# A change to a kernel

A Trainium2 kernel in raw Bass. Each change is traced through the code before it is run; then its result is given, and at the end why.

## The inputs

From the reference program:

~~~python
kernel_name = 'mk_early_fusion_d1_tok_img768_r4_4321bd'
~~~

The reference program's inputs, by name, type and shape:

~~~text
x: float32 [4, 3, 64, 64]
txt: float32 [4, 128, 192]
L0_tok_conv_w: float32 [192, 3, 4, 4]
L0_tok_conv_b: float32 [192]
L0_tok_k_w: float32 [96, 192]
L0_tok_k_b: float32 [96]
L0_tok_v_w: float32 [96, 192]
L0_tok_v_b: float32 [96]
L0_tok_q_w: float32 [96, 192]
L0_tok_q_b: float32 [96]
L0_tok_proj_w: float32 [192, 96]
L0_tok_proj_b: float32 [192]
L0_attn_Wqkv: float32 [192, 576]
L0_attn_bqkv: float32 [576]
L0_attn_Wb1: float32 [192, 128]
L0_attn_Wb2: float32 [128, 60]
L0_attn_temperature: float32 [1]
L0_attn_Wproj: float32 [192, 192]
L0_attn_bproj: float32 [192]
L0_attn_ln_w: float32 [192]
L0_attn_ln_b: float32 [192]
L0_attn_mn_w: float32 [16]
L0_attn_mn_b: float32 [16]
L0_ffn_router_w: float32 [8, 192]
L0_ffn_w1: float32 [8, 512, 192]
L0_ffn_w2: float32 [8, 192, 512]
~~~

## The kernel

This version passes the check below. Parts that the changes do not touch are left out, as marked.

~~~python
from contextlib import ExitStack
from math import log, prod
import concourse.bass as bass
from concourse import mybir
ALU = mybir.AluOpType
ACT = mybir.ActivationFunctionType
F32 = mybir.dt.float32
F16 = mybir.dt.float16
I32 = mybir.dt.int32
U32 = mybir.dt.uint32
AX_X = mybir.AxisListType.X
P = 128
B = 4
NI = 256
D = 192
DC = D // 2
KD = 96
NP1 = 3 * 4 * 4 + 1
CT = 3
T = B * CT
IT = NI // P
H = 12
DH = D // H
SLOT = 4 * DH
HG = P // SLOT
G = H // HG
GB = G // 2
VS = 64.0
FS = 16.0
VE = DH + 1
R = 128
E = 8
FI = 512
MC = FI // P
NS = T * 2 + E - 1
NSP = NS + 1
LEAD = 7
STEP = 8
LAG = 2
assert (NS - LEAD) % STEP == 0
WIN = STEP + LAG
WINDOWS = [0] + list(range(LEAD - LAG, NS - LAG, STEP))
assert WIN * 3 < 32 and LEAD <= WIN
NTOK = T * P
WS = 256.0
# ... lines 46 to 49 left out
XW = W2L + MC * D
STG = 2048
EPS = 1e-5
PI = 3.141592653589793
RSQRT_MAGIC = float(0x5F3759DF)
NO_TOKEN = 100000.0
SUM_SHARED = (2,)
SUM_ORDER = (0, 1, 3) + SUM_SHARED
assert sorted(SUM_ORDER) == list(range(B))
def build(nc, A, x2_dram, y_dram, out):
    with ExitStack() as ctx:
        def sb(name, shape, dt=F32):
            return ctx.enter_context(nc.sbuf_tensor(name, shape, dt))
        def sem(name):
            return ctx.enter_context(nc.semaphore(name))
        bank = [ctx.enter_context(nc.psum_tensor(f"bank{i}", [P, 512], F32)) for i in range(8)]
        def parts_of(name, *shapes):
# ... lines 67 to 76 left out
            assert at_ <= max_words[name]
            return views
        places = {}
        max_words = {"first_place": 2 * CT * D, "second_place": 2 * CT * D, "fourth_place": 2 * D, "third_place": 2 * (D + 2 * D + 3 * R + D)}
        wtok, btok, pjt = parts_of("first_place", (DC, 2, 3 * KD), (1, 3 * KD), (KD, D))
        (o,) = parts_of("first_place", (P, 2, CT * H * DH))
        o = o.rearrange("p b (h e) -> p b h e", e=DH)
        (bias_half,) = parts_of("first_place", (1, 3 * D))
        bias_half = bias_half.bitcast(F16).rearrange("p (v n) -> p v n", v=2)
        bq, pr = parts_of("second_place", (1, 3 * D), (P, T, 4 * H))
        (x2,) = parts_of("second_place", (P, 2, CT * D))
        x2 = x2.rearrange("p b (c d) -> p b c d", d=D)
        xn, eb, th, g1, g1T, xs = parts_of("third_place", (P, 2, D), (P, 2, 2 * D), (P, 2, R), (P, 2, R), (P, 2, P), (P, 2 * D))
        xs = xs.bitcast(F16).rearrange("p (b n) -> p b n", b=2)
        osq, x2T, keep, ls, ex, pb, tmp, selsum, tot, inc, sel2 = parts_of(
            "third_place", (P, CT * H, DH), (DC, CT, 2 * P), (P, E, T), (P, T, E), (P, T, E), (P, T, E), (P, T, E), (P, T, E), (P, E, T), (P, E, T), (P, 2 * T * E))
        sel2 = sel2.rearrange("p (k t e) -> p k t e", k=2, e=E)
        x2T = x2T.rearrange("p b (c n) -> p b c n", n=P)
        wv, pjb = parts_of("fourth_place", (NP1, D), (1, D))
        (passed,) = parts_of("fourth_place", (1, NSP, E))
        ident = sb("ident", [P, P])
        ident16 = sb("ident16", [P, P], F16)
        causal = sb("causal", [P, P])
        before = sb("before", [P, P])
        ones = sb("ones", [P, P])
        ones16 = sb("ones16", [1, P], F16)
        headmask = sb("headmask", [P, G, HG, VE])
        ln_fs = sb("ln_fs", [P, 1])
        qkT = sb("qkT", [P, 2, G * P])
        qT, kT = (qkT[:, i, :].bitcast(F16).rearrange("p (b n) -> p b n", b=2) for i in range(2))
        xp1 = qkT[:].rearrange("p a n -> p (a n)")[0:NP1, 0:B * NI]
        early = sb("early", [P, 2 * STG])
        stage = early[:].rearrange("p (b n) -> p b n", b=2)
        atm = sb("atm", [P, HG, G, P])
        cwb = sb("cwb", [DC, 2, NP1])
        unit = sb("unit", [1, NP1])
        axt = sb("axt", [KD, 3, NP1])
        mt = sb("mt", [NP1, NP1])
        at_half = sb("at_half", [P, 2, HG, G, P], F16)
        wq = at_half[:].rearrange("p v i g l -> p (v i g l)").bitcast(F32)[:, 0:2 * (3 * D + R)].rearrange("p (c n) -> p c n", c=2)
        gsb = atm[:].rearrange("p i g l -> p (i g l)")[0:NP1, 0:B * NI]
        prob = early[:, 0:2 * IT * NI].rearrange("p (b n m) -> p b n m", b=2, n=IT)
        probT = early[:, 2 * IT * NI:4 * IT * NI].rearrange("p (b n m) -> p b n m", b=2, n=IT)
        vs = early[:, 4 * IT * NI:4 * IT * NI + B * IT * D].rearrange("p (t d) -> p t d", d=D)
        nmax = sb("nmax", [P, B * IT])
        nbias = sb("nbias", [P, B * IT])
        rsum = sb("rsum", [P, B * IT])
        rinv = sb("rinv", [P, B * IT])
        h = sb("h", [P, T, D])
        w_half = sb("w_half", [P, 2, 2, 3 * D + R], F16)
        lnw = sb("lnw", [P, 2])
        lnb = sb("lnb", [P, 2])
        wb2 = sb("wb2", [R, 4 * H])
        wp = sb("wp", [DC + 1, 2, D])
        mnw = sb("mnw", [DC, 1])
        mnb = sb("mnb", [DC, 1])
        bp = sb("bp", [DC + 1, D])
        temp = sb("temp", [P, 1])
        htemp = sb("htemp", [P, 1])
        stat = sb("stat", [P, T, 6])
        mv = sb("mv", [P, T, 2])
        nwt = sb("nwt", [P, 6, CT * H])
        r1 = sb("r1", [P, T])
        r12 = sb("r12", [P, T])
        nmr = sb("nmr", [P, T])
        sh = sb("sh", [P, T])
        xT = sb("xT", [P, 2, 3, P], F16)
        qk = sb("qk", [P, T, 2 * H, 4, DH], F16)
        ga = sb("ga", [P, T, 2 * H])
        gb = sb("gb", [P, T, 2 * H])
        gc = sb("gc", [P, T, H])
        gd = sb("gd", [P, T, H])
        gate1 = sb("gate1", [P, T, H])
        v32 = sb("v32", [P, T * H, DH])
        vg = sb("vg", [P, T * H, 2, VE], F16)
        state = sb("state", [P, G * HG * VE])
        st_half = sb("st_half", [P, 2, 2, G * HG * VE], F16)
        rden = sb("rden", [P, 2, H])
        osum = sb("osum", [P, CT * H])
# ... lines 156 to 174 left out
        at = [0]
        def carve(words):
            at[0] += words
            return late[:, at[0] - words:at[0]]
        cola = carve(T * P).bitcast(F16).rearrange("p (n c) -> p n c", c=P)
        cole = carve(2 * T * NSP).rearrange("p (n c) -> p n c", c=NSP)
# ... lines 181 to 214 left out
        s_step = sem("step")
        s_ones_ready = sem("ones_ready")
        s_g_mm = sem("g_mm")
        s_g_ready = sem("g_ready")
        s_vp_mm = sem("vp_mm")
        s_vp_ready = sem("vp_ready")
        s_score_mm = sem("score_mm")
        s_nbias_ready = sem("nbias_ready")
        s_prob_ready = sem("prob_ready")
        s_rinv_ready = sem("rinv_ready")
        s_pT_mm = sem("pT_mm")
        s_pT_ready = sem("pT_ready")
        s_himg_mm = sem("himg_mm")
        s_himg_ready = sem("himg_ready")
        s_wqhigh_ready = sem("wqhigh_ready")
        s_wqlow_ready = sem("wqlow_ready")
        s_xn_ready = sem("xn_ready")
        s_xhigh_ready = sem("xhigh_ready")
        s_xlow_ready = sem("xlow_ready")
        s_xT_mm = sem("xT_mm")
        s_xT_ready = sem("xT_ready")
        s_qk_mm = sem("qk_mm")
        s_vb_mm = sem("vb_mm")
        s_exp_ready = sem("exp_ready")
        s_f32_ready = sem("f32_ready")
        s_fhigh_ready = sem("fhigh_ready")
        s_feat_ready = sem("feat_ready")
        s_tanh_ready = sem("tanh_ready")
        s_v_ready = sem("v_ready")
# ... lines 244 to 286 left out
        s_iota_ready = sem("iota_ready")
# ... lines 288 to 319 left out
        PT = T - CT
# ... lines 321 to 328 left out
        def staged(n, rows=P):
            kind, e0 = jobs[n]
            width, low_rows, high, low = parts[kind]
            ne = STG // width
            return (stage[0:rows, n % 2, 0:ne * width].rearrange("p (e c) -> p e c", c=width),
                    by_expert[0:rows, e0:e0 + ne, high:high + width], by_expert[0:rows, e0:e0 + ne, low:low + width])
        def twice(t, n):
            return eb[:, t % 2, n * D:(n + 1) * D].rearrange("p (h e) -> p h e", e=DH).unsqueeze(2).broadcast_to([P, H, 2, DH])
        def half_of(t, n, low):
            heads = qk[:, t, n * H:(n + 1) * H]
            if n == 0:
                return heads[:, :, 2 * low:2 * low + 2, :]
            return heads.rearrange("p h (a b) e -> p h a b e", b=2)[:, :, :, low, :]
        yt = [v[:, 0:T * D].rearrange("p (t d) -> p t d", t=T) for v in (v32[:].rearrange("p t e -> p (t e)"), late)]
        block = ctx.enter_context(nc.Block())
        @block.sync
        def _(sp):
            for dst, src in ((cwb, A["cwb"]), (wtok, A["wtok"]), (btok, A["btok"]), (unit, A["unit"]), (pjt, A["pjt"]), (pjb, A["pjb"])):
                sp.dma_start(dst[:], src).then_inc(s_tok_loaded, 16)
            sp.dma_start(xp1, A["xp1"]).then_inc(s_img_loaded, 16)
            for b in range(B):
                sp.dma_start(h[:, CT * b + IT, :], A["txt"][b]).then_inc(s_txt_loaded, 16)
            for dst, src_ in ((wq, A["wq"]), (lnw[:], A["lnw"]), (lnb[:], A["lnb"]), (bq, A["bqkv"]),
                             (wb2[:], A["wb2"]), (wp[0:DC, :, :], A["wp"]), (mnw[:], A["mnw"]), (mnb[:], A["mnb"]),
                             (bp[DC:DC + 1, :], A["bproj"]), (temp[:], A["temp"]), (wr[:], A["wr"])):
                sp.dma_start(dst, src_).then_inc(s_attn_loaded, 16)
            sp.wait_ge(s_himg_mm, B)
            for n, (kind, e0) in enumerate(jobs):
                if n >= 2:
                    sp.wait_ge(s_w_low, n - 1)
                width = parts[kind][0]
                cols = STG // width * width
                w = A[kind][:, e0 * width:e0 * width + cols]
                if kind == "w1b":
                    for r in range(2):
                        sp.dma_start(stage[r * 64:(r + 1) * 64, n % 2, 0:cols], w).then_inc(s_w_loaded[n % 2], 16)
                else:
                    sp.dma_start(stage[:, n % 2, 0:cols], w).then_inc(s_w_loaded[n % 2], 16)
            for t in range(T):
                sp.wait_ge(s_xhi_ready, 2 * (t + 1))
                sp.wait_ge(s_xlo_ready, 2 * (t + 1))
                sp.dma_start(x2_dram[t * P:(t + 1) * P, :], xr[:, t % (2 * CT), :]).then_inc(s_x2_stored[t // CT % 2], 16)
            for k in range(4):
                sp.wait_ge(s_scattered[k], 16 * len(range(k, NS, 4)))
            for b in range(B):
                for k in range(2):
                    r0 = k * NTOK + b * CT * P
                    sp.dma_start(yt[k][:, b * CT:(b + 1) * CT, :], y_dram[r0:r0 + CT * P, :].rearrange("(c p) d -> p c d", p=P)).then_inc(s_y_loaded[k][b], 16)
            for i, b in enumerate(SUM_ORDER):
                sp.wait_ge(s_sum_ready, (i + 1) * CT)
                sp.dma_start(out[b].rearrange("(c p) d -> p c d", p=P), h[:, b * CT:(b + 1) * CT, :]).then_inc(s_out_done, 16)
            sp.wait_ge(s_out_done, 16 * B)
        @block.gpsimd
        def _(pool):
            step = [0]
            def link(ins):
                step[0] += 1
                ins.then_inc(s_pool_step, 1)
                pool.wait_ge(s_pool_step, step[0])
# ... lines 388 to 397 left out
                                   pattern=[[-1, P]], channel_multiplier=1).then_inc(s_const_ready, 1)
            pool.affine_select(out=causal[:], in_=causal[:], compare_op=ALU.is_ge, fill=0.0, base=0,
                               pattern=[[1, P]], channel_multiplier=-1).then_inc(s_const_ready, 1)
            pool.affine_select(out=before[:], in_=before[:], compare_op=ALU.is_ge, fill=0.0, base=-1,
                               pattern=[[1, P]], channel_multiplier=-1).then_inc(s_const_ready, 1)
            link(pool.affine_select(out=headmask[:], in_=headmask[:], compare_op=ALU.is_ge, fill=0.0, base=0,
                                    pattern=[[0, G], [-SLOT, HG], [0, VE]], channel_multiplier=1))
            pool.affine_select(out=headmask[:], in_=headmask[:], compare_op=ALU.is_ge, fill=0.0, base=SLOT - 1,
                               pattern=[[0, G], [SLOT, HG], [0, VE]], channel_multiplier=-1).then_inc(s_const_ready, 1)
            for dst, pattern, base, mul in ((iota_e, [[1, E]], -E, 0), (iota_p, [[1, P]], 0, 0), (iota_p16, [[1, P]], 0, 0),
                                            (row1, [[0, 1]], 1, 1), (choice1, [[1, 2 * T]], 1, 0)):
                pool.iota(dst[:], pattern, base=base, channel_multiplier=mul, allow_small_or_imprecise_dtypes=True).then_inc(s_iota_ready, 1)
            pool.wait_ge(s_wqhigh_ready, 2)
            pool.tensor_tensor(w_half[:, 1, 0, :], wq[:, 0, :], w_half[:, 0, 0, :], ALU.subtract).then_inc(s_wqlow_ready, 1)
            pool.tensor_tensor(w_half[0:D - P, 1, 1, :], wq[0:D - P, 1, :], w_half[0:D - P, 0, 1, :], ALU.subtract).then_inc(s_wqlow_ready, 1)
            pool.tensor_tensor(bias_half[:, 1, :], bq, bias_half[:, 0, :], ALU.subtract).then_inc(s_wqlow_ready, 1)
            for n in range(len(jobs)):
                w, high, low = staged(n, parts[jobs[n][0]][1])
                pool.wait_ge(s_w_high, n + 1)
                pool.tensor_tensor(low, w, high, ALU.subtract).then_inc(s_w_low, 1)
            def gather(i):
                if i >= 4:
                    pool.wait_ge(s_xe_mm, i - 3)
                pool.indirect_dma_start(xg[:, i % 4, :], None, x2_dram, bass.IndirectOffsetOnAxis(ap=tok_row[:, i:i + 1], axis=0),
                                        bounds_check=NTOK - 1, oob_is_err=False).then_inc(s_gathered[i % 4], 16)
            def scatter(i):
                pool.wait_ge(s_y_ready, i + 1)
                pool.indirect_dma_start(y_dram, bass.IndirectOffsetOnAxis(ap=dst_row[:, i:i + 1], axis=0), ye[:, i % 4, :], None,
                                        bounds_check=2 * NTOK - 1, oob_is_err=False).then_inc(s_scattered[i % 4], 16)
# ... lines 427 to 444 left out
        def _(pe):
# ... lines 446 to 463 left out
            def scores(b):
                pe.wait_ge(s_g_ready, b // 2 + 1)
                if b >= 2:
                    pe.wait_ge(s_prob_ready, IT * (b - 1))
                else:
                    pe.wait_ge(s_axt_ready, 1)
                    pe.wait_ge(s_mt_ready, 1)
                for n in range(IT):
                    q0 = b * NI + n * P
                    mm = pe.matmul(bank[b % 2][:, n * NI:(n + 1) * NI], xp1[:, q0:q0 + P], gsb[:, b * NI:(b + 1) * NI], start=True, stop=True)
                mm.then_inc(s_score_mm, 1)
            def values(i):
                pe.wait_ge(s_wv_ready, 1)
                if i >= 2:
                    pe.wait_ge(s_vp_ready, i - 1)
                for n in range(IT):
                    m0 = (i * IT + n) * P
                    mm = pe.matmul(bank[5 + i % 2][:, n * D:(n + 1) * D], xp1[:, m0:m0 + P], wv, start=True, stop=True)
                mm.then_inc(s_vp_mm, 1)
            def prob_t(b):
                pe.wait_ge(s_prob_ready, IT * (b + 1))
                if b == 0:
                    pe.wait_ge(s_const_ready, 5)
                    pe.wait_ge(s_wv_ready, 1)
                if b >= 2:
                    pe.wait_ge(s_pT_ready, b - 1)
                for n in range(IT):
                    for j in range(IT):
                        mm = pe.transpose(bank[2 + b % 2][:, j * NI + n * P:j * NI + (n + 1) * P], prob[:, b % 2, n, j * P:(j + 1) * P], ident[:])
                mm.then_inc(s_pT_mm, 1)
            def himg(b):
                pe.wait_ge(s_pT_ready, b + 1)
                if b == 0:
                    pe.wait_ge(s_vp_ready, B)
                if b >= 2:
                    pe.wait_ge(s_himg_ready, IT * (b - 1))
                for n in range(IT):
                    for j in range(IT):
                        mm = pe.matmul(bank[5 + b % 2][:, n * D:(n + 1) * D], probT[:, b % 2, j, n * P:(n + 1) * P], vs[:, b * IT + j, :],
                                       start=(j == 0), stop=(j == IT - 1))
                mm.then_inc(s_himg_mm, 1)
# ... lines 505 to 525 left out
                prob_t(b)
                himg(b)
            def x_t(t):
                pe.wait_ge(s_xlow_ready, 2 * (t + 1))
                if t >= 2:
                    pe.wait_ge(s_xT_ready, t - 1)
                else:
                    pe.wait_ge(s_prob_ready, B * IT)
                ps = bank[t % 2][:, 0:3 * P // 2].bitcast(F16)
                for j in range(3):
                    mm = pe.transpose(ps[:, j * P:(j + 1) * P], xs[:, t % 2, j * P:(j + 1) * P], ident16[:])
                mm.then_inc(s_xT_mm, 1)
            def projected(out_, t, c0, c1, biased):
                x_, w = xT[:, t % 2], w_half[:, :, :, c0:c1]
                pe.matmul(out_, x_[:, 0], w[:, 0, 0], start=True, stop=False)
                pe.matmul(out_, x_[:, 1], w[:, 0, 0], start=False, stop=False)
                pe.matmul(out_, x_[:, 0], w[:, 1, 0], start=False, stop=False)
                pe.matmul(out_, x_[:, 2], w[:, 0, 1], start=False, stop=False)
                for v in range(2):
                    pe.matmul(out_[:, 0:biased], ones16[:], bias_half[:, v, c0:c0 + biased], start=False, stop=False)
                return pe.matmul(out_, x_[0:D - P, 2], w[0:D - P, 1, 1], start=False, stop=True)
            def qkv(t):
                pe.wait_ge(s_xT_ready, t + 1)
                if t == 0:
                    pe.wait_ge(s_wqlow_ready, 3)
                    pe.wait_ge(s_ones_ready, 3)
                    pe.wait_ge(s_pT_ready, B)
                    pe.wait_ge(s_himg_ready, B * IT)
                if t >= 2:
                    pe.wait_ge(s_f32_ready, t - 1)
                projected(bank[2 + t % 2][:, 0:2 * D], t, 0, 2 * D, 2 * D).then_inc(s_qk_mm, 1)
                if t >= 2:
                    pe.wait_ge(s_v_ready, t - 1)
                    pe.wait_ge(s_g1_ready, t - 1)
                projected(bank[4 + t % 2][:, 0:D + R], t, 2 * D, 3 * D + R, D).then_inc(s_vb_mm, 1)
            def hidden_t(t):
                pe.wait_ge(s_g1_ready, t + 1)
                if t >= 1:
                    pe.wait_ge(s_gT_ready, t)
                pe.transpose(bank[6][:, 0:P], g1[:, t % 2, :], ident[:]).then_inc(s_gT_mm, 1)
            def params(t):
                pe.wait_ge(s_gT_ready, t + 1)
                if t >= 1:
                    pe.wait_ge(s_pr_ready, t)
                pe.matmul(bank[7][:, 0:4 * H], g1T[:, t % 2, :], wb2[:], start=True, stop=True).then_inc(s_pr_mm, 1)
            x_t(0)
            for t in range(T + 2):
# ... lines 573 to 580 left out
            def take(u):
                if u == 0:
                    pe.wait_ge(s_xT_ready, T)
                else:
                    pe.wait_ge(s_t0_free, u)
                    pe.wait_ge(s_t1_free, u)
            def heads_t(t):
                u = use["tr", t]
                take(u)
                pe.wait_ge(s_feat_ready, 2 * (t + 1))
                for half, full in ((0, s_t0_full), (1, s_t1_full)):
                    for g in range(G):
                        h0 = half * H + g * HG
                        mm = pe.transpose(bank[half][:, 0:G * P // 2].bitcast(F16)[:, g * P:(g + 1) * P], qk[:, t, h0:h0 + HG].rearrange("p h s e -> p (h s e)"), ident16[:])
                    mm.then_inc(full, 1)
            def scores_of(i, n):
                return bank[2 + 2 * i + n]
            def qk_products(t):
                pe.wait_ge(s_t0_free, use["tr", t] + 1)
# ... lines 600 to 646 left out
            def outputs_t(t):
                b, c = divmod(t, CT)
                u = use["o", t]
                take(u)
                pe.wait_ge(s_ohat_ready, b + 1)
                for j in range(2):
                    mm = pe.transpose(bank[0][0:DC, j * P:(j + 1) * P],
                                      o[:, b % 2, c * H:(c + 1) * H, :].rearrange("p h e -> p (h e)")[:, j * DC:(j + 1) * DC], ident[:])
                mm.then_inc(s_t0_full, 1)
            def project(t):
                u = use["o", t]
                pe.wait_ge(s_t0_free, u + 1)
                if t == 0:
                    pe.wait_ge(s_wp_ready, 3)
                for j in range(2):
                    mm = pe.matmul(bank[1][:, 0:D], oT[0:DC + j, u % 2, j, :], wp[0:DC + j, j, :], start=(j == 0), stop=(j == 1))
                mm.then_inc(s_t1_full, 1)
            def route(b):
                take(use["x", b])
                pe.wait_ge(s_x2_ready, (b + 1) * CT)
                for i in range(CT):
                    for j in range(2):
                        c0 = i % 2 * 2 * P + j * P
                        mm = pe.transpose(bank[i // 2][0:DC, c0:c0 + P], x2[:, b % 2, i, j * DC:(j + 1) * DC], ident[:])
                    if i:
                        mm.then_inc((s_t0_full, s_t1_full)[i - 1], 1)
# ... lines 673 to 697 left out
            def last_route(b):
# ... lines 699 to 704 left out
                for i in range(CT):
                    for j in range(2):
                        c0 = i % 2 * 2 * P + j * P
                        mm = pe.transpose(bank[b0 + i // 2][0:DC, c0:c0 + P], x2[:, b % 2, i, j * DC:(j + 1) * DC], ident[:])
                    if i:
# ... lines 710 to 734 left out
            pe.wait_ge(s_sel_ready, 1)
            pe.wait_ge(s_ones_ready, 1)
            mv_ = selsum.rearrange("p t e -> p (t e)")
            pe.matmul(bank[0][:, 0:T * E], before[:], mv_, start=True, stop=True)
# ... lines 739 to 745 left out
            def rows_t(i, k, rnd, first=False):
                pe.wait_ge(s_gathered[k], 16 * (rnd + 1))
                if not first:
                    pe.wait_ge(s_xe_ready, i - 1)
                ps = bank[k % 2][:, 0:3 * P // 2].bitcast(F16)
                for j in range(3):
                    mm = pe.transpose(ps[:, j * P:(j + 1) * P], xg[:, k, j * P:(j + 1) * P], ident16[:])
                mm.then_inc(s_xe_mm, 1)
            def weights(n, count=WIN):
                word = pe.value_load(expert[0:1, bass.ds(n, 1)], min_val=0, max_val=8 ** WIN - 1)
                return [wx[:, bass.ds(pe.snap(((word >> 3 * k) & 7) * XW), XW)] for k in range(count)]
            def up(i, k, w, first=False):
                pe.wait_ge(s_xe_ready, i + 1)
                if not first:
                    pe.wait_ge(s_high_ready, i - 1)
                k %= 2
                o_ = bank[2 + k][:, :]
                pe.matmul(o_, xe[:, k, 0:P], w[:, W1H:W1H + FI], start=True, stop=False)
                pe.matmul(o_, xe[:, k, P:2 * P], w[:, W1H:W1H + FI], start=False, stop=False)
                pe.matmul(o_, xe[:, k, 0:P], w[:, W1L:W1L + FI], start=False, stop=False)
                pe.matmul(o_, xe[:, k, 2 * P:3 * P], w[:, W1BH:W1BH + FI], start=False, stop=False)
                pe.matmul(o_, xe[0:D - P, k, 2 * P:3 * P], w[0:D - P, W1BL:W1BL + FI], start=False, stop=True).then_inc(s_up_mm, 1)
            def act_t(i, k, first=False):
                pe.wait_ge(s_low_ready, i + 1)
                if not first:
                    pe.wait_ge(s_actT_high, i)
                    pe.wait_ge(s_actT_low, i)
                k %= 2
                for v, half in enumerate((acth, actl)):
                    ps = bank[6 + v][:, 0:FI // 2].bitcast(F16)
                    for m in range(MC):
                        mm = pe.transpose(ps[:, m * P:(m + 1) * P], half[:, k, m * P:(m + 1) * P], ident16[:])
                mm.then_inc(s_actT_mm, 1)
# ... lines 779 to 819 left out
        def _(act):
# ... lines 821 to 828 left out
            def softmax(b):
                act.wait_ge(s_nbias_ready, b + 1)
                if b >= 2:
                    act.wait_ge(s_pT_mm, b - 1)
                for n in range(IT):
                    i = b * IT + n
                    act.activation(prob[:, b % 2, n, :], bank[b % 2][:, n * NI:(n + 1) * NI], ACT.Exp, bias=nbias[:, i:i + 1],
                                   scale=KD ** -0.5, accum_out=rsum[:, i:i + 1]).then_inc(s_prob_ready, 1)
            def himg(b):
                act.wait_ge(s_himg_mm, b + 1)
                act.wait_ge(s_rinv_ready, b + 1)
                for n in range(IT):
                    i = b * IT + n
                    act.activation(h[:, b * CT + n, :], bank[5 + b % 2][:, n * D:(n + 1) * D], ACT.Copy, scale=rinv[:, i:i + 1]).then_inc(s_himg_ready, 1)
            softmax(0)
            softmax(1)
            for b in range(B):
# ... lines 846 to 848 left out
                if b == 1:
                    act.wait_ge(s_wq_ready, 4)
                    act.activation(w_half[:, 0, :, :], wq, ACT.Copy).then_inc(s_wqhigh_ready, 1)
                    act.activation(bias_half[:, 0, :], bq, ACT.Copy).then_inc(s_wqhigh_ready, 1)
            def x_high(t):
                act.wait_ge(s_xn_ready, t + 1)
                if t >= 2:
                    act.wait_ge(s_xT_mm, t - 1)
                act.activation(xs[:, t % 2, 0:P], xn[:, t % 2, 0:P], ACT.Copy).then_inc(s_xhigh_ready, 1)
                act.activation(xs[:, t % 2, 2 * P:P + D], xn[:, t % 2, P:D], ACT.Copy).then_inc(s_xhigh_ready, 1)
            x_high(0)
            x_high(1)
            for t in range(T + 2):
                if t < T:
                    act.wait_ge(s_qk_mm, t + 1)
                    if t >= 2:
                        act.wait_ge(s_feat_ready, 2 * (t - 1))
                    act.activation(eb[:, t % 2, :], bank[2 + t % 2][:, 0:2 * D], ACT.Exp, bias=ln_fs[:, 0:1], scale=1.0 / FS).then_inc(s_exp_ready, 1)
                    if t + 2 < T:
                        x_high(t + 2)
                    act.wait_ge(s_vb_mm, t + 1)
                    if t >= 2:
                        act.wait_ge(s_g1_ready, t - 1)
# ... lines 872 to 885 left out
            def heads_t(t):
                u = use["tr", t]
                if t >= 2:
                    act.wait_ge(s_at_mm, t - 1)
                    act.wait_ge(s_num_mm, t - 1)
                act.wait_ge(s_t0_full, u + 1)
                act.activation(qT[:, t % 2, :], bank[0][:, 0:G * P // 2].bitcast(F16), ACT.Copy).then_inc(s_t0_free, 1)
                act.wait_ge(s_t1_full, u + 1)
                act.activation(kT[:, t % 2, :], bank[1][:, 0:G * P // 2].bitcast(F16), ACT.Copy).then_inc(s_t1_free, 1)
# ... lines 895 to 904 left out
            def values_high(b):
                act.wait_ge(s_gated, b + 1)
                act.activation(vg[:, b * CT * H:(b + 1) * CT * H, 0, 0:DH], v32[:, b * CT * H:(b + 1) * CT * H, :], ACT.Copy).then_inc(s_vhigh_ready, 1)
            def rows_high(b):
                for c in range(CT):
                    act.wait_ge(s_x2_ready, b * CT + c + 1)
                    if b >= 2:
                        act.wait_ge(s_x2_stored[b % 2], 16 * CT)
                    xrow = xr[:, b % 2 * CT + c, :]
                    act.activation(xrow[:, 0:P], x2[:, b % 2, c, 0:P], ACT.Copy).then_inc(s_xhi_ready, 1)
                    act.activation(xrow[:, 2 * P:P + D], x2[:, b % 2, c, P:D], ACT.Copy).then_inc(s_xhi_ready, 1)
            values_high(0)
            heads_t(1)
            for t in range(T + 1):
                if t < T:
                    for n in range(4):
# ... lines 921 to 923 left out
                        i, g0 = n // 2, n % 2 * GB
                        act.activation(at_half[:, 0, i, g0:g0 + GB, :], atm[:, i, g0:g0 + GB, :], ACT.Copy).then_inc(s_athigh_ready, 1)
                    if t % CT < 2:
                        n = t // CT * 2 + t % CT
# ... lines 928 to 974 left out
            def silu(i, k, first=False):
                act.wait_ge(s_up_mm, i + 1)
                if not first:
                    act.wait_ge(s_low_ready, i - 1)
                    act.wait_ge(s_actT_mm, i - 1)
                act.activation(act32[:, k, :], bank[2 + k][:, :], ACT.Silu, scale=1.0 / WS).then_inc(s_act_ready, 1)
                act.activation(acth[:, k, :], bank[2 + k][:, :], ACT.Silu, scale=1.0 / WS).then_inc(s_high_ready, 1)
            def high_t(i, k, first=False):
                act.wait_ge(s_actT_mm, i + 1)
                if not first:
                    act.wait_ge(s_down_mm, i - 1)
                act.activation(actT[:, k, 0, :], bank[6][:, 0:FI // 2].bitcast(F16), ACT.Copy).then_inc(s_actT_high, 1)
# ... lines 987 to 1001 left out
        def _(dve):
            step = [0]
            def link(ins):
                step[0] += 1
                ins.then_inc(s_step, 1)
                dve.wait_ge(s_step, step[0])
            def after(ins):
                step[0] += 1
                ins.then_inc(s_step, 1)
                return step[0]
            def rsqrt_steps(y, a, w):
                sq = nwt[:, 5, 0:w]
# ... lines 1014 to 1019 left out
                    yield
                    dve.wait_ge(s_step, n)
                    n = after(dve.tensor_tensor(sq, y, y, ALU.mult))
                    yield
                    dve.wait_ge(s_step, n)
                    n = after(dve.scalar_tensor_tensor(out=sq, in0=sq, scalar=-0.5, in1=a, op0=ALU.mult, op1=ALU.mult))
                    yield
                    dve.wait_ge(s_step, n)
                    n = after(dve.scalar_tensor_tensor(out=y, in0=sq, scalar=1.5, in1=y, op0=ALU.add, op1=ALU.mult))
                yield
                dve.wait_ge(s_step, n)
            dve.memset(ones[:], 1.0).then_inc(s_ones_ready, 1)
            dve.memset(ones16[:], 1.0).then_inc(s_ones_ready, 1)
            dve.memset(oT[DC:DC + 1, :, :, :], 1.0).then_inc(s_ones_ready, 1)
            link(dve.memset(vg[:, :, 0, DH:VE], 1.0))
            link(dve.memset(vg[:, :, 1, DH:VE], 0.0))
            dve.wait_ge(s_axt_mm, 1)
            dve.tensor_copy(axt[:].rearrange("p a n -> p (a n)"), bank[0][0:KD, 0:3 * NP1]).then_inc(s_axt_ready, 1)
            dve.wait_ge(s_setup_mm, 1)
            dve.tensor_copy(mt[:], bank[1][0:NP1, 0:NP1]).then_inc(s_mt_ready, 1)
            def negmax(b):
                dve.wait_ge(s_score_mm, b + 1)
                i = b * IT
                link(dve.tensor_reduce(nmax[:, i:i + IT], bank[b % 2][:, :].rearrange("p (n m) -> p n m", n=IT), AX_X, ALU.max, negate=True))
                dve.tensor_scalar(nbias[:, i:i + IT], nmax[:, i:i + IT], KD ** -0.5, None, ALU.mult).then_inc(s_nbias_ready, 1)
            negmax(0)
            negmax(1)
            def biases():
# ... lines 1048 to 1050 left out
                dve.tensor_tensor(wp[DC:DC + 1, 1, :], bank[3][DC:DC + 1, 0:D], bp[DC:DC + 1, :], ALU.add).then_inc(s_wp_ready, 1)
                n = after(dve.tensor_tensor(bq[:, 0:512], bank[4][0:1, 0:512], bq[:, 0:512], ALU.add))
                n = after(dve.tensor_tensor(bq[:, 512:3 * D], bank[7][0:1, 0:3 * D - 512], bq[:, 512:3 * D], ALU.add))
                dve.wait_ge(s_step, n)
                for w, scale in ((slice(0, 2 * D), FS), (slice(2 * D, 3 * D), VS)):
                    n = after(dve.tensor_scalar(bq[:, w], bq[:, w], scale, None, ALU.mult))
                n = after(dve.tensor_scalar(htemp[:], temp[:], 0.1, 2.0, ALU.max, ALU.min))
                dve.wait_ge(s_step, n)
                n = after(dve.tensor_scalar(htemp[:], htemp[:], 0.5, None, ALU.mult))
            def weight_scales():
                for c in range(2):
                    for w, scale in ((slice(0, 2 * D), FS), (slice(2 * D, 3 * D), VS)):
                        dve.tensor_scalar(wq[:, c, w], wq[:, c, w], lnw[:, c:c + 1], scale, ALU.mult, ALU.mult).then_inc(s_wq_ready, 1)
                    dve.tensor_scalar(wp[0:DC, c, :], wp[0:DC, c, :], mnw[:, 0:1], None, ALU.mult).then_inc(s_wp_ready, 1)
            def moments(t, src):
                link(dve.bn_stats(stat[:, t, :], src))
                link(dve.bn_aggr(mv[:, t, :], stat[:, t, :]))
            def two_norms(t0, t1):
                n = t1 - t0
                a, r = nwt[:, 0, 0:2 * n], nwt[:, 1, 0:2 * n]
                link(dve.tensor_scalar(a[:, 0:n], mv[:, t0:t1, 1], EPS, None, ALU.add))
                link(dve.scalar_tensor_tensor(out=a[:, n:2 * n], in0=a[:, 0:n], scalar=EPS, in1=mv[:, t0:t1, 1], op0=ALU.mult, op1=ALU.add))
                for _ in rsqrt_steps(r, a, 2 * n):
                    pass
                dve.tensor_copy(r12[:, t0:t1], r[:, n:2 * n])
                dve.scalar_tensor_tensor(out=nmr[:, t0:t1], in0=mv[:, t0:t1, 0], scalar=-1.0, in1=r[:, n:2 * n], op0=ALU.mult, op1=ALU.mult)
                link(dve.tensor_tensor(a[:, 0:n], r[:, 0:n], a[:, n:2 * n], ALU.mult))
                link(dve.scalar_tensor_tensor(out=sh[:, t0:t1], in0=a[:, 0:n], scalar=0.5, in1=r[:, n:2 * n], op0=ALU.mult, op1=ALU.mult))
# ... lines 1079 to 1100 left out
            def normalize(t):
                if t >= 2:
                    dve.wait_ge(s_xlow_ready, 2 * (t - 1))
                dve.tensor_scalar(xn[:, t % 2, :], h[:, t, :], r12[:, t:t + 1], nmr[:, t:t + 1], ALU.mult, ALU.add).then_inc(s_xn_ready, 1)
            def x_low(t):
                dve.wait_ge(s_xhigh_ready, 2 * (t + 1))
                dve.tensor_tensor(xs[:, t % 2, P:2 * P], xn[:, t % 2, 0:P], xs[:, t % 2, 0:P], ALU.subtract).then_inc(s_xlow_ready, 1)
                dve.tensor_tensor(xs[:, t % 2, P + D:2 * D], xn[:, t % 2, P:D], xs[:, t % 2, 2 * P:P + D], ALU.subtract).then_inc(s_xlow_ready, 1)
            def x_t(t):
                dve.wait_ge(s_xT_mm, t + 1)
                if t >= 2:
                    dve.wait_ge(s_vb_mm, t - 1)
                dve.tensor_copy(xT[:, t % 2, :, :].rearrange("p c n -> p (c n)"), bank[t % 2][:, 0:3 * P // 2].bitcast(F16)).then_inc(s_xT_ready, 1)
            normalize(0)
            normalize(1)
            x_low(0)
            x_low(1)
            x_t(0)
            for n in range(IT):
                dve.wait_ge(s_himg_ready, (B - 1) * IT + n + 1)
                moments((B - 1) * CT + n, h[:, (B - 1) * CT + n, :])
            two_norms(T - CT, T)
            def features_low(t):
                for n in range(2):
                    dve.wait_ge(s_fhigh_ready, 2 * t + n + 1)
                    dve.tensor_tensor(half_of(t, n, 1), twice(t, n), half_of(t, n, 0), ALU.subtract).then_inc(s_feat_ready, 1)
            for t in range(T):
                if t + 1 < T:
# ... lines 1129 to 1146 left out
            dve.wait_ge(s_ga_ready, 2)
            dve.tensor_tensor(gc[:], gb[:, :, 0:H], gb[:, :, H:2 * H], ALU.subtract).then_inc(s_dph_ready, 1)
            link(dve.tensor_scalar(ga[:], ga[:], 1.0, None, ALU.add))
            link(dve.tensor_tensor(ga[:, :, 0:H], ga[:, :, 0:H], ga[:, :, H:2 * H], ALU.mult))
# ... lines 1151 to 1158 left out
            def gated_values(b):
                w = slice(b * CT * H, (b + 1) * CT * H)
                g_ = gate1[:].rearrange("p t h -> p (t h)")[:, w]
                dve.tensor_tensor(v32[:, w, :], v32[:, w, :], g_.unsqueeze(2).broadcast_to([P, CT * H, DH]), ALU.mult).then_inc(s_gated, 1)
            def values_low(b):
                w = slice(b * CT * H, (b + 1) * CT * H)
                dve.wait_ge(s_vhigh_ready, b + 1)
                dve.tensor_tensor(vg[:, w, 1, 0:DH], v32[:, w, :], vg[:, w, 0, 0:DH], ALU.subtract).then_inc(s_vg_ready, 1)
            def second_norm(b):
                t0 = b * CT
# ... lines 1169 to 1180 left out
            def rows_low(b):
                for cc in range(CT):
                    dve.wait_ge(s_xhi_ready, 2 * (b * CT + cc + 1))
                    xrow, xf = xr[:, b % 2 * CT + cc, :], x2[:, b % 2, cc, :]
                    dve.tensor_tensor(xrow[:, P:2 * P], xf[:, 0:P], xrow[:, 0:P], ALU.subtract).then_inc(s_xlo_ready, 1)
                    dve.tensor_tensor(xrow[:, P + D:2 * D], xf[:, P:D], xrow[:, 2 * P:P + D], ALU.subtract).then_inc(s_xlo_ready, 1)
            def head_norm(b):
                ob = o[:, b % 2, :, :]
# ... lines 1189 to 1195 left out
                dve.wait_ge(s_step, n)
                n = after(dve.tensor_tensor(ob, ob, osum[:].unsqueeze(2).broadcast_to([P, CT * H, DH]), ALU.subtract))
                yield
                dve.wait_ge(s_step, n)
# ... lines 1200 to 1210 left out
            def go_on(chain):
                next(chain, None)
            def finish(chain):
                for _ in chain:
                    pass
            gated_values(0)
            for t in range(T + 1):
# ... lines 1218 to 1222 left out
                if t < T:
# ... lines 1224 to 1226 left out
                    for n in range(4):
                        i, g0 = n // 2, n % 2 * GB
                        dve.tensor_tensor(atm[:, i, g0:g0 + GB, :], bank[2 + n][:, 0:GB * P].rearrange("p (g l) -> p g l", g=GB),
                                          causal[:].unsqueeze(1).broadcast_to([P, GB, P]), ALU.mult).then_inc(s_mask_done, 1)
                        go_on(chain)
# ... lines 1232 to 1257 left out
                if t < T:
# ... lines 1259 to 1262 left out
                    for n in range(4):
                        i, g0 = n // 2, n % 2 * GB
                        dve.wait_ge(s_athigh_ready, 4 * t + n + 1)
                        dve.tensor_tensor(at_half[:, 1, i, g0:g0 + GB, :], atm[:, i, g0:g0 + GB, :], at_half[:, 0, i, g0:g0 + GB, :],
                                          ALU.subtract).then_inc(s_atlow_ready, 1)
                        go_on(chain)
                    if c < 2:
                        dve.wait_ge(s_sthigh_ready, 2 * b + c + 1)
                        dve.tensor_tensor(st_half[:, t % 2, 1, :], state[:], st_half[:, t % 2, 0, :], ALU.subtract).then_inc(s_state_ready, 1)
                finish(chain)
                if t % CT == 2 and 0 <= t - 8:
# ... lines 1274 to 1281 left out
            def bt(v, n=E):
                return v.unsqueeze(2).broadcast_to([P, T, n])
            def be(v):
                return v.unsqueeze(1).broadcast_to([P, T, E])
# ... lines 1286 to 1312 left out
            link(dve.tensor_reduce(mx, lg[:], AX_X, ALU.max))
            dve.tensor_tensor(ls, lg[:], bt(mx), ALU.subtract).then_inc(s_ls_ready, 1)
            dve.wait_ge(s_ls_ready, 1)
            def first_of(eq, dst):
                link(dve.tensor_tensor(eq, eq, be(iota_e[:]), ALU.mult))
                link(dve.tensor_reduce(mx, eq, AX_X, ALU.min))
                link(dve.tensor_tensor(dst, be(iota_e[:]), bt(mx), ALU.is_equal))
# ... lines 1320 to 1380 left out
            def rows_t(i, k, first=False):
                dve.wait_ge(s_xe_mm, i + 1)
                if not first:
                    dve.wait_ge(s_up_mm, i - 1)
                dve.tensor_copy(xe[:, k, :], bank[k][:, 0:3 * P // 2].bitcast(F16)).then_inc(s_xe_ready, 1)
            def low(i, k, first=False):
                dve.wait_ge(s_high_ready, i + 1)
                if not first:
                    dve.wait_ge(s_actT_mm, i - 1)
                dve.tensor_tensor(actl[:, k, :], act32[:, k, :], acth[:, k, :], ALU.subtract).then_inc(s_low_ready, 1)
            def low_t(i, k, first=False):
                dve.wait_ge(s_actT_mm, i + 1)
                if not first:
                    dve.wait_ge(s_down_mm, i - 1)
                dve.tensor_copy(actT[:, k, 1, :], bank[7][:, 0:FI // 2].bitcast(F16)).then_inc(s_actT_low, 1)
            def result(i, k, rnd=None):
                dve.wait_ge(s_down_mm, i + 1)
                if rnd is not None:
                    dve.wait_ge(s_scattered[k], 16 * rnd)
                dve.tensor_scalar(ye[:, k, :], bank[4 + k % 2][:, 0:D], 1.0 / WS, None, ALU.mult).then_inc(s_y_ready, 1)
# ... lines 1401 to 1451 left out
def kernel(**inputs):
# ... lines 1453 to 1457 left out
    two = lambda w: np.ascontiguousarray(w.reshape(2, DC, -1).transpose(1, 0, 2))
# ... lines 1459 to 1463 left out
    lay = {
# ... lines 1465 to 1478 left out
        "mnw": np.tile(a["L0_attn_mn_w"], DC // DH)[:, None],
        "mnb": np.tile(a["L0_attn_mn_b"], DC // DH)[:, None],
# ... lines 1481 to 1489 left out
    aps = {k: nc.dram_tensor(f"in_{k}", arrays[f"in_{k}"].shape, F32, kind="ExternalInput").ap() for k in lay}
    x2_dram = nc.dram_tensor("x2_rows", (NTOK, 2 * D), F16, kind="Internal").ap()
    y_dram = nc.dram_tensor("y_rows", (2 * NTOK, D), F32, kind="Internal").ap()
    out = nc.dram_tensor("out_0", (B, CT * P, D), F32, kind="ExternalOutput").ap()
# ... lines 1494 to 1497 left out
~~~

## The check

Each version is built for the chip and then run in the instruction-level simulator with its race detector on. The run must end, and the outputs must be finite and agree with the reference within bounds. A version can fail by a data race, a semaphore race, a deadlock, NaN or inf, wrong values, a read of memory that it has not written, or a refusal by the build. The simulator fills memory that was never written with NaN and refuses most reads of bytes that still belong to an earlier tile.

## Change 1, to the kernel above

~~~diff
--- before.py
+++ after.py
@@ -99,7 +99,6 @@
         causal = sb("causal", [P, P])
         before = sb("before", [P, P])
         ones = sb("ones", [P, P])
-        ones16 = sb("ones16", [1, P], F16)
         headmask = sb("headmask", [P, G, HG, VE])
         ln_fs = sb("ln_fs", [P, 1])
         qkT = sb("qkT", [P, 2, G * P])
@@ -136,11 +135,10 @@
         stat = sb("stat", [P, T, 6])
         mv = sb("mv", [P, T, 2])
         nwt = sb("nwt", [P, 6, CT * H])
-        r1 = sb("r1", [P, T])
         r12 = sb("r12", [P, T])
         nmr = sb("nmr", [P, T])
         sh = sb("sh", [P, T])
-        xT = sb("xT", [P, 2, 3, P], F16)
+        xT = atm[:].rearrange("p i g l -> p (i g l)")[:, B * NI:B * NI + 4 * P].bitcast(F16).rearrange("p (b c n) -> p b c n", b=2, c=4)
         qk = sb("qk", [P, T, 2 * H, 4, DH], F16)
         ga = sb("ga", [P, T, 2 * H])
         gb = sb("gb", [P, T, 2 * H])
@@ -228,6 +226,8 @@
         s_himg_ready = sem("himg_ready")
         s_wqhigh_ready = sem("wqhigh_ready")
         s_wqlow_ready = sem("wqlow_ready")
+        s_biaslow_ready = sem("biaslow_ready")
+        s_bias_placed = sem("bias_placed")
         s_xn_ready = sem("xn_ready")
         s_xhigh_ready = sem("xhigh_ready")
         s_xlow_ready = sem("xlow_ready")
@@ -352,6 +352,10 @@
                              (wb2[:], A["wb2"]), (wp[0:DC, :, :], A["wp"]), (mnw[:], A["mnw"]), (mnb[:], A["mnb"]),
                              (bp[DC:DC + 1, :], A["bproj"]), (temp[:], A["temp"]), (wr[:], A["wr"])):
                 sp.dma_start(dst, src_).then_inc(s_attn_loaded, 16)
+            sp.wait_ge(s_wqhigh_ready, 2)
+            sp.wait_ge(s_biaslow_ready, 1)
+            for v in range(2):
+                sp.dma_start(w_half[D - P + v:D - P + v + 1, 1, 1, 0:3 * D], bias_half[:, v, :]).then_inc(s_bias_placed, 16)
             sp.wait_ge(s_himg_mm, B)
             for n, (kind, e0) in enumerate(jobs):
                 if n >= 2:
@@ -408,9 +412,9 @@
                                             (row1, [[0, 1]], 1, 1), (choice1, [[1, 2 * T]], 1, 0)):
                 pool.iota(dst[:], pattern, base=base, channel_multiplier=mul, allow_small_or_imprecise_dtypes=True).then_inc(s_iota_ready, 1)
             pool.wait_ge(s_wqhigh_ready, 2)
+            pool.tensor_tensor(bias_half[:, 1, :], bq, bias_half[:, 0, :], ALU.subtract).then_inc(s_biaslow_ready, 1)
             pool.tensor_tensor(w_half[:, 1, 0, :], wq[:, 0, :], w_half[:, 0, 0, :], ALU.subtract).then_inc(s_wqlow_ready, 1)
             pool.tensor_tensor(w_half[0:D - P, 1, 1, :], wq[0:D - P, 1, :], w_half[0:D - P, 0, 1, :], ALU.subtract).then_inc(s_wqlow_ready, 1)
-            pool.tensor_tensor(bias_half[:, 1, :], bq, bias_half[:, 0, :], ALU.subtract).then_inc(s_wqlow_ready, 1)
             for n in range(len(jobs)):
                 w, high, low = staged(n, parts[jobs[n][0]][1])
                 pool.wait_ge(s_w_high, n + 1)
@@ -535,29 +539,28 @@
                 for j in range(3):
                     mm = pe.transpose(ps[:, j * P:(j + 1) * P], xs[:, t % 2, j * P:(j + 1) * P], ident16[:])
                 mm.then_inc(s_xT_mm, 1)
-            def projected(out_, t, c0, c1, biased):
+            def projected(out_, t, c0, c1):
                 x_, w = xT[:, t % 2], w_half[:, :, :, c0:c1]
                 pe.matmul(out_, x_[:, 0], w[:, 0, 0], start=True, stop=False)
                 pe.matmul(out_, x_[:, 1], w[:, 0, 0], start=False, stop=False)
                 pe.matmul(out_, x_[:, 0], w[:, 1, 0], start=False, stop=False)
                 pe.matmul(out_, x_[:, 2], w[:, 0, 1], start=False, stop=False)
-                for v in range(2):
-                    pe.matmul(out_[:, 0:biased], ones16[:], bias_half[:, v, c0:c0 + biased], start=False, stop=False)
-                return pe.matmul(out_, x_[0:D - P, 2], w[0:D - P, 1, 1], start=False, stop=True)
+                return pe.matmul(out_, x_[0:D - P + 2, 3], w[0:D - P + 2, 1, 1], start=False, stop=True)
             def qkv(t):
                 pe.wait_ge(s_xT_ready, t + 1)
                 if t == 0:
-                    pe.wait_ge(s_wqlow_ready, 3)
-                    pe.wait_ge(s_ones_ready, 3)
+                    pe.wait_ge(s_wqlow_ready, 2)
+                    pe.wait_ge(s_bias_placed, 32)
+                    pe.wait_ge(s_ones_ready, 4)
                     pe.wait_ge(s_pT_ready, B)
                     pe.wait_ge(s_himg_ready, B * IT)
                 if t >= 2:
                     pe.wait_ge(s_f32_ready, t - 1)
-                projected(bank[2 + t % 2][:, 0:2 * D], t, 0, 2 * D, 2 * D).then_inc(s_qk_mm, 1)
+                projected(bank[2 + t % 2][:, 0:2 * D], t, 0, 2 * D).then_inc(s_qk_mm, 1)
                 if t >= 2:
                     pe.wait_ge(s_v_ready, t - 1)
                     pe.wait_ge(s_g1_ready, t - 1)
-                projected(bank[4 + t % 2][:, 0:D + R], t, 2 * D, 3 * D + R, D).then_inc(s_vb_mm, 1)
+                projected(bank[4 + t % 2][:, 0:D + R], t, 2 * D, 3 * D + R).then_inc(s_vb_mm, 1)
             def hidden_t(t):
                 pe.wait_ge(s_g1_ready, t + 1)
                 if t >= 1:
@@ -1029,7 +1032,8 @@
                 yield
                 dve.wait_ge(s_step, n)
             dve.memset(ones[:], 1.0).then_inc(s_ones_ready, 1)
-            dve.memset(ones16[:], 1.0).then_inc(s_ones_ready, 1)
+            dve.memset(w_half[D - P:D - P + 2, 1, 1, 3 * D:3 * D + R], 0.0).then_inc(s_ones_ready, 1)
+            dve.memset(xT[D - P:D - P + 2, :, 3, :], 1.0).then_inc(s_ones_ready, 1)
             dve.memset(oT[DC:DC + 1, :, :, :], 1.0).then_inc(s_ones_ready, 1)
             link(dve.memset(vg[:, :, 0, DH:VE], 1.0))
             link(dve.memset(vg[:, :, 1, DH:VE], 0.0))
@@ -1110,7 +1114,9 @@
                 dve.wait_ge(s_xT_mm, t + 1)
                 if t >= 2:
                     dve.wait_ge(s_vb_mm, t - 1)
-                dve.tensor_copy(xT[:, t % 2, :, :].rearrange("p c n -> p (c n)"), bank[t % 2][:, 0:3 * P // 2].bitcast(F16)).then_inc(s_xT_ready, 1)
+                ps = bank[t % 2][:, 0:3 * P // 2].bitcast(F16)
+                dve.tensor_copy(xT[0:D - P, t % 2, 3, :], ps[0:D - P, 2 * P:3 * P])
+                dve.tensor_copy(xT[:, t % 2, 0:3, :].rearrange("p c n -> p (c n)"), ps).then_inc(s_xT_ready, 1)
             normalize(0)
             normalize(1)
             x_low(0)
~~~

### Trace

1. The hunks in order.
- `ones16` (one fp16 row) is dropped.
- `r1` is dropped. `xT` becomes an fp16 view `[P, 2, 4, P]` over `atm` from word `B * NI`.
- Semaphores `s_biaslow_ready` and `s_bias_placed` are added.
- The sync queue gets two waits and two DMAs from `bias_half` into `w_half` partitions 64 and 65.
- Pool does the bias subtraction first, incrementing the new semaphore. `s_wqlow_ready` loses one increment.
- `projected` loses the two bias matmuls, and its last matmul uses 66 rows and xT chunk 3. `qkv` waits for wqlow 2, placed 32 and ones 4.
- DVE: the `ones16` memset is replaced by memsets of `w_half` rows 64:66 and `xT` rows 64:66.
- DVE `x_t` makes two copies instead of one.

2. Does the new xT fit? D = 192, H = 12, DH = 16, SLOT = 64, so HG = 2 and G = 6. `atm` holds 2 * 6 * 128 = 1536 words per partition. The view takes words 1024 to 1536, which is 512 words or 1024 fp16, and 2 * 4 * 128 = 1024. It ends exactly at the end of `atm`. SBUF use only shrinks.

3. Who else touches those words early? `gsb` is `atm` words 0 to B*NI = 1024 on partitions 0:49. It is disjoint from xT, so image-score reads and xT writes never meet. No other printed early use of `atm` exists; `wq` lives in `at_half`, a separate tensor.

4. Who overwrites xT late? The attention loop on DVE writes `atm[:, i, g0:g0 + GB, :]`. At t=0, n=2 covers words 768:1152 and n=3 covers 1152:1536, over both xT buffers. Could PE still be reading xT in `qkv(11)`? The masked data comes from banks 2 to 5, written by PE products that follow every `qkv` in program order. The Trainium skill, in its tensor-engine page, says matmuls start and complete in program order. The exact wait is in the left-out lines, but DVE cannot consume those banks without a wait on these later matmuls, which existed before. Also `dve.wait_ge(s_ga_ready, 2)` precedes the loop, behind the gate parameters. Nothing here leaves the overwrite unordered.

5. Contents of the last matmul. xs columns 256:320 are the high half of features 128:192 and 320:384 the low half. After transposing, chunk 2 has high in partitions 0:64 and low in 64:128. The old last product used `x_[0:D - P, 2]`, the high part, against the low weights. The new `dve.tensor_copy(xT[0:D - P, t % 2, 3, :], ps[0:D - P, 2 * P:3 * P])` copies precisely that high part to chunk 3. Rows 64 and 65 hold 1.0, and the weights there hold bias high (v=0) and bias low (v=1). The sum therefore adds high plus low bias to each column.

6. Are all 66 rows written for all columns? Rows 0:64 of `w_half[:, 1, 1]` come from Pool over all 704 columns. Rows 64 and 65 get columns 0:576 by DMA and 576:704 as zero by memset, `3 * D:3 * D + R`. The qk call reads 0:384 and the vb call 384:704. The old bias covered 0:384 and then D = 192 more, 384:576; R columns had none. This matches. Chunk 3 of xT has rows 64:66 set for both buffers by `xT[D - P:D - P + 2, :, 3, :]`, and `x_t` rewrites only 0:64 of that chunk and 0:3 of the others, so the ones survive all twelve trips.

7. Do writers of `w_half` collide? ACT writes `w_half[:, 0, :, :]`, index 0 of the first free dim. Pool writes `[:,1,0,:]` and rows 0:64 of `[1,1]`. DMA and memset have rows 64:66 in disjoint columns. No byte has two writers.

8. Do the DMAs see complete sources? `sp.wait_ge(s_wqhigh_ready, 2)` needs both ACT casts, the second being bias high. `sp.wait_ge(s_biaslow_ready, 1)` needs Pool's low bias. Only these increments exist in printed code. Source and destination are each `[1, 576]` fp16, so no cast is asked of the HWDGE. Both DMAs share `s_bias_placed`, but PE waits for the full 32, which only both complete transfers can give.

9. Could sync's waits stall the program? Sync has already issued token, image, text and attention loads. The ACT casts need `s_wq_ready` 4, from DVE after those loads; Pool needs only wqhigh 2 after its constants. Sync's later staging loads feed none of that. At `qkv(0)` PE waits for the DMAs, which wait on ACT's b == 1 pass. That pass depends on image-phase PE work issued before. No cycle is seen.

10. Counts on `s_ones_ready`: ones 1, w_half 2, xT 3, oT 4, all from DVE. `qkv` waits 4, so it covers oT as 3 did before. The printed later wait for 1 still means `ones`. On `s_wqlow_ready` Pool now gives two increments and PE waits 2. Does a left-out line still wait for 3? None of the printed ones does, and an unseen one cannot be assumed.

11. The unsignalled first copy in `x_t`. PE waits `s_xT_ready`, raised only by the second copy. Could the first be incomplete? The skill's page on the PSUM buffer calls VectorE's queue strict FIFO, but FIFO alone is about issue. The vector-engine page adds that the next op does not start until the pipe empties, while warning that this is no visibility fence for an immediate reader. The reader here waits on the completion of a later, longer copy, which ends after the first. `two_norms` relies on the same thing: r12 is copied without an increment and read behind a later `link`. The order stands.

12. Reuse within `x_t`. At t = 2, both copies follow `dve.wait_ge(s_vb_mm, t - 1)` = 1, after all reads of buffer 0 by `qkv(0)`. At t = 11 the wait is 10, covering `qkv(9)` on buffer 1. PE's rewrite of bank t%2 waits `s_xT_ready`, raised after both bank reads. The bank pairing is unchanged.

13. Lifetimes of the bias storage. `bias_half` shares first_place with `o`; `bq` shares second_place with `x2`. Pool's bq read reaches PE through biaslow, the DMA and placed 32; attention writes to `o` and `x2` come behind that. Pool's reads of `wq` are covered by wqlow 2 before `at_half` is rewritten.

14. Operand legality. Memsets and copies start at partition 64 or 0. The matmul contracts 66 rows from partition 0 on both operands, outputs 384 or 320 columns, at most one bank, with start only on the first product and stop on the last. The DVE copy reads PSUM and writes SBUF.

15. Removed names: `ones16` and `r1` have no remaining printed use. Left-out lines, such as `second_norm`, cannot be checked for `r1`, `ones16` or an old xT shape.

16. Weighing: no fault follows from the printed lines. The riskiest new access is PE's read of `w[0:D - P + 2, 1, 1]` against DMA-written rows 64 and 65, closed by `pe.wait_ge(s_bias_placed, 32)` with `pe.wait_ge(s_ones_ready, 4)`. The next is the atm overlap, closed by in-order matmul completion. The version is expected to pass, with residual doubt on unseen waits and names.

Verdict before the run: it passes the check (chance of passing: 87 in 100).

### Result

The version passed the check.

## Why change 1 passed

A near version failed with a data race:

~~~text
RaceCondition: Serialization hazard (Pool instruction with Q7 core 4 writing SBUF partitions 64-79 then Pool instruction with Q7 core 0 writing SBUF partitions 64-79): the earlier instruction is Pool instruction #22 and engine Pool is only synchronized with Pool instructions through #16 when the current instruction issues; two Q7 cores both reading, or both writing, the same 16 SBUF partitions at the same time can corrupt data and hang the Pool engine (seen on trn2 hardware). Make the Pool engine wait for the earlier instruction's completion before it issues the current one.
Earlier instruction:
[cut]
~~~

From that version to this one:

~~~diff
--- before.py
+++ after.py
@@ -412,5 +412,4 @@
                                             (row1, [[0, 1]], 1, 1), (choice1, [[1, 2 * T]], 1, 0)):
                 pool.iota(dst[:], pattern, base=base, channel_multiplier=mul, allow_small_or_imprecise_dtypes=True).then_inc(s_iota_ready, 1)
-            pool.memset(w_half[D - P:D - P + 2, 1, 1, 3 * D:3 * D + R], 0.0).then_inc(s_wqlow_ready, 1)
             pool.wait_ge(s_wqhigh_ready, 2)
             pool.tensor_tensor(bias_half[:, 1, :], bq, bias_half[:, 0, :], ALU.subtract).then_inc(s_biaslow_ready, 1)
@@ -551,7 +550,7 @@
                 pe.wait_ge(s_xT_ready, t + 1)
                 if t == 0:
-                    pe.wait_ge(s_wqlow_ready, 3)
+                    pe.wait_ge(s_wqlow_ready, 2)
                     pe.wait_ge(s_bias_placed, 32)
-                    pe.wait_ge(s_ones_ready, 3)
+                    pe.wait_ge(s_ones_ready, 4)
                     pe.wait_ge(s_pT_ready, B)
                     pe.wait_ge(s_himg_ready, B * IT)
@@ -1034,4 +1033,5 @@
                 dve.wait_ge(s_step, n)
             dve.memset(ones[:], 1.0).then_inc(s_ones_ready, 1)
+            dve.memset(w_half[D - P:D - P + 2, 1, 1, 3 * D:3 * D + R], 0.0).then_inc(s_ones_ready, 1)
             dve.memset(xT[D - P:D - P + 2, :, 3, :], 1.0).then_inc(s_ones_ready, 1)
             dve.memset(oT[DC:DC + 1, :, :, :], 1.0).then_inc(s_ones_ready, 1)
~~~

The easiest place to break was who zeroes rows 64 and 65 of the last weight block. In the near version Pool did it: `pool.memset(w_half[D - P:D - P + 2, 1, 1, 3 * D:3 * D + R], 0.0)`, with `D - P` = 64. Q7 cores are counted from the operand's start partition, so core 0 writes there, inside partitions 64-79. An earlier Pool instruction starting at partition 0 writes the same partitions with core 4.

The message gives this pair: core 4 in instruction #22, then core 0, with Pool synchronized only through #16. #22 is likely one of the iotas just before the memset. No wait on Pool's own completion stood between them. The rule that decides the case comes from the message: two cores writing the same 16 partitions need a completion wait between them, even where the bytes differ.

This version issues the zeroing as `dve.memset(w_half[D - P:D - P + 2, 1, 1, 3 * D:3 * D + R], 0.0).then_inc(s_ones_ready, 1)`. The Pool subtractions in this change all start at partition 0, so a core keeps its own partitions. Four DVE memsets now raise `s_ones_ready`, and `pe.wait_ge(s_ones_ready, 4)` covers them; Pool's two remaining `s_wqlow_ready` increments match `pe.wait_ge(s_wqlow_ready, 2)`.

The trace in hindsight. The forecast was right. Steps 6, 8 and 10 decided it: all 66 rows written, 32 from two DMAs, four memset increments. No step asked which Q7 core serves which partitions; step 7 asked only whether bytes collide, and step 14 checked start partitions without Pool.

Step 11 is false in "the next op does not start until the pipe empties": the Trainium skill's vector page says a next op that is not held starts earlier, and by its model the second copy, with the same start quadrants, is not held. The pass settles that the checker accepts this order; the chip is not run.

Step 4 rested on DVE's left-out wait before the mask products and on the left-out body of `qk_products`, step 9 on left-out ACT lines, step 15 on `second_norm`. The pass settles these for the simulator.

To carry over. When a change adds or moves a Pool compute instruction whose operand starts at a partition other than 0, count the Q7 cores from that start and compare with the Pool instructions not yet waited for, even where no byte is shared.
